# A change to a kernel

A Trainium2 kernel in raw Bass. Each change is traced through the code before it is run; then its result is given, and at the end why.

## The inputs

From the reference program:

~~~python
kernel_name = 'mk_flamingo_gated_d2_seqx_r4_b6da94'
~~~

The reference program's inputs, by name, type and shape:

~~~text
x: float32 [4, 512, 512]
ctx_2048: float32 [4, 512, 512]
mask_BxSxS2_ff0: float32 [4, 512, 512]
g_xattn: float32 [2]
g_ffn: float32 [2]
L0_ffn_w_r: float32 [512]
L0_ffn_b_r: float32 []
L0_ffn_w1: float32 [512, 2048]
L0_ffn_b1: float32 [2048]
L0_ffn_w2: float32 [2048, 512]
L0_ffn_b2: float32 [512]
L1_xattn_wq: float32 [512, 512]
L1_xattn_bq: float32 [512]
L1_xattn_wk: float32 [512, 512]
L1_xattn_bk: float32 [512]
L1_xattn_wv: float32 [512, 512]
L1_xattn_bv: float32 [512]
L1_xattn_wo: float32 [512, 512]
L1_xattn_bo: float32 [512]
L1_ffn_W1: float32 [2048, 512]
L1_ffn_W2: float32 [512, 2048]
~~~

## The kernel

This version passes the check below. Parts that the changes do not touch are left out, as marked.

~~~python
from contextlib import ExitStack
import concourse.bass as bass
from concourse import mybir
F32 = mybir.dt.float32
BF16 = mybir.dt.bfloat16
I32 = mybir.dt.int32
I16 = mybir.dt.int16
F32R = mybir.dt.float32r
FP8 = mybir.dt.float8e4
ALU = mybir.AluOpType
ACT = mybir.ActivationFunctionType
AX = mybir.AxisListType
P = 128
# ... lines 14 to 17 left out
ROUND = 1.5 * 2.0 ** 23
LOW = 2.0 ** 14
TURN = ROUND + LOW
# ... lines 21 to 23 left out
def rows(ap, b):
    return ap[b].rearrange("(t p) c -> p t c", p=P)
class Link:
    def __init__(self, eng, semaphore, per, b):
        self.eng, self.sem, self.per, self.b, self.count = eng, semaphore, per, b, 0
# ... lines 29 to 34 left out
def layer_norm_stats(dve, link, src, stats):
    for t in range(src.shape[1]):
        dve.bn_stats(stats[:, t, :], src[:, t, :]).then_inc(link.sem, 1)
        link.count += 1
# ... lines 39 to 60 left out
):
    with ExitStack() as ctx:
        sh = Shared()
        C = x.shape[2]
# ... lines 65 to 80 left out
def layer0(nc, sh, x, ctx_in, g_xattn, g_ffn, w_r, b_r, w1, b1, w2, b2, wq, wk, wv, wo, x_mid):
    B, S, C = x.shape
    DF = w1.shape[1]
    T = S // P
    CT_ = C // P
# ... lines 86 to 93 left out
    with ExitStack() as ctx:
# ... lines 95 to 101 left out
        def sem(name):
            return ctx.enter_context(nc.semaphore(name))
        K = 1024
        xn = sb("xn", [P, T, C])
# ... lines 106 to 125 left out
        stats = sb("stats", [P, T, 6])
# ... lines 127 to 163 left out
        x_loaded = sem("x_loaded")
# ... lines 165 to 173 left out
        ctxT_psum = sem("ctxT_psum")
# ... lines 175 to 205 left out
        with nc.Block() as block:
# ... lines 207 to 262 left out
            def _(act):
# ... lines 264 to 268 left out
                act.dma_start(b1_col[:, :], b1.rearrange("(f p) -> p f", p=P),
                              allow_slow_non_contiguous=True).then_inc(consts_loaded, 16)
# ... lines 271 to 454 left out
            def _(dve):
# ... lines 456 to 528 left out
                def whole_weights():
                    link = Link(dve, chain_w, 0, 0)
                    dve.wait_ge(xsel_psum, 4 * B)
                    for i in range(2):
# ... lines 533 to 538 left out
                        for t in range(CT_):
                            dve.tensor_scalar(w[:, t, :], w[:, t, :], sh.w_inv[:, i, t:t + 1], ROUND,
                                              ALU.mult, ALU.add).then_inc(link.sem, 1)
# ... lines 542 to 544 left out
                def feed_forward(b, more):
# ... lines 546 to 554 left out
                    for j in range(JT):
                        dve.wait_ge(osel_psum, b * JT + j + 1)
                        dve.tensor_tensor(osel[:, j, :], psum[j][:, :], b2_row[:, :], ALU.add).then_inc(osel_ready, 1)
# ... lines 558 to 561 left out
                    for t in range(T):
                        dve.wait_ge(ffn_psum, b * T + t + 1)
                        dve.scalar_tensor_tensor(xres[:, b, t, :], psum[4 + t][:, :], gate_f0, xres[:, b, t, :],
                                                 ALU.mult, ALU.add).then_inc(x2_ready, 1)
                dve.memset(primer[:, 0:1], 0.0).then_inc(x1_ready, 1)
                link = Link(dve, chain_a, CHAIN_A, 0)
                dve.wait_ge(x_loaded, 16)
# ... lines 569 to 580 left out
def layer1(nc, sh, x_mid, ctx_in, mask, bq, bk, bv, bo, bw1, bw2, out):
    B, S, C = x_mid.shape
    DF = bw1.shape[0]
    T = S // P
    CT_ = C // P
    FT = DF // P
    FQ = DF // 512
    HEADS = 16
    HD = C // HEADS
    HPG = P // HD
    GROUPS = HEADS // HPG
# ... lines 592 to 597 left out
    v_dram = nc.dram_tensor("v_dram", (B, S, C), F32, kind="Internal").ap()
    with ExitStack() as ctx:
# ... lines 600 to 606 left out
        def sem(name):
            return ctx.enter_context(nc.semaphore(name))
# ... lines 609 to 620 left out
        bq_col = sb("bq_col", [P, CT_])
        bk_col = sb("bk_col", [P, CT_])
# ... lines 623 to 631 left out
        bw_inv = sb("bw_inv", [P, 2])
# ... lines 633 to 635 left out
        xn = sb("xn2", [P, T, C])
        stats = sb("stats2", [P, T, 6])
# ... lines 638 to 642 left out
        rstd_q = sb("rstd_q", [P, T])
        shift_q = sb("shift_q", [P, T])
        scale_q = sb("scale_q", [P, T])
        inv_q = sb("inv_q", [P, T])
        held = sb("held", [P, 16])
        amax = sb("amax", [P, T])
        scale = sb("scale", [P, T])
# ... lines 650 to 657 left out
        vv = sb("vv", [P, T, C])
# ... lines 659 to 665 left out
        x_in = at("x_in2", [P, T, C], F32, x_at)
# ... lines 667 to 680 left out
        q_hi = at("q_hi", [P, CT_, S], F32R, xres_at)
# ... lines 682 to 687 stand in the diff
        bias_cols_loaded = sem("bias_cols_loaded")
# ... lines 689 to 700 left out
        bw_inv_ready = sem("bw_inv_ready")
        bw_rounded = sem("bw_rounded")
# ... lines 703 to 709 stand in the diff
        ctxT_lo_ready = sem("ctxT_lo_ready2")
        k_psum = sem("k_psum")
        k_hi_ready = sem("k_hi_ready")
        k_lo_ready = sem("k_lo_ready")
        k_saved = sem("k_saved")
        v_psum = sem("v_psum")
        v_ready = sem("v_ready")
        v_saved = sem("v_saved")
        rstd_q_ready = sem("rstd_q_ready")
        xnq_ready = sem("xnq_ready")
        inv_q_ready = sem("inv_q_ready")
        xnq_rounded = sem("xnq_rounded")
        sx_ready = sem("sx_ready")
        sxrow_psum = sem("sxrow_psum")
        sxrow_ready = sem("sxrow_ready")
        q_psum = sem("q_psum")
        q_scaled = sem("q_scaled")
        q_hi_ready = sem("q_hi_ready")
        q_lo_ready = sem("q_lo_ready")
        q_saved = sem("q_saved")
        x_loaded = sem("x_loaded2")
        m_loaded = sem("m_loaded")
        vv_loaded = sem("vv_loaded")
        k4_loaded = [sem(f"k4_loaded_{g}") for g in range(GROUPS)]
        q4_loaded = [sem(f"q4_loaded_{g}") for g in range(GROUPS)]
        chain2 = sem("chain2")
        qx_ready = sem("qx_ready")
        qxT_psum = sem("qxT_psum")
# ... lines 738 to 765 left out
        HG = 2 * GROUPS
        UH = UNITS // HG
        GU = UNITS // GROUPS
# ... lines 769 to 788 left out
        with nc.Block() as block:
            @block.gpsimd
            def _(pool):
                def save_keys(b):
                    pool.wait_ge(k_hi_ready, b * CT_ + CT_)
                    pool.wait_ge(k_lo_ready, b * CT_ + CT_)
                    for i, part in enumerate((k_hi, k_lo)):
                        pool.dma_start(k_dram[b, i].rearrange("(c p) s -> p c s", p=P),
                                       part[:, :, :].bitcast(F32)).then_inc(k_saved, 16)
                def save_values(b):
                    pool.wait_ge(v_ready, b * T + T)
                    pool.dma_start(rows(v_dram, b), v_out[b][:, :, :]).then_inc(v_saved, 16)
                def save_queries(b):
                    pool.wait_ge(q_hi_ready, b * CT_ + CT_)
                    pool.wait_ge(q_lo_ready, b * CT_ + CT_)
                    for i, part in enumerate((q_hi, q_lo)):
                        pool.dma_start(q_dram[b, i].rearrange("(c p) s -> p c s", p=P),
# ... lines 806 to 813 stand in the diff
                        pool.tensor_tensor(xres[:, t, :], xres[:, t, :], xn[:, t, :], ALU.add).then_inc(x3_ready, 1)
# ... lines 815 to 817 left out
            def _(sp):
# ... lines 819 to 825 stand in the diff
                                     k_dram[b, part, P * g:P * (g + 1), :].rearrange("(r d) s -> d r s", d=HD)
                                     ).then_inc(k4_loaded[g], 16)
                def load_queries(b, g):
                    for i, part in enumerate((0, 0, 1, 1)):
                        sp.dma_start(q4[HD * i:HD * (i + 1), HPG * g:HPG * (g + 1), :].bitcast(F32),
# ... lines 831 to 878 stand in the diff
                        sp.dma_start(x_in[:, :, :], rows(x_mid, b + 1)).then_inc(x_loaded, 16)
                        for g in range(GROUPS):
                            sp.wait_ge(score_psum, b * UNITS + GU * (g + 1))
                            sp.wait_ge(k_saved, 32 * (b + 2))
                            sp.wait_ge(q_saved, 32 * (b + 2))
                            load_keys(b + 1, g)
                            load_queries(b + 1, g)
                        sp.wait_ge(masked_ready, (b + 1) * UNITS)
                        sp.dma_start(m_in[:, :, :], rows(mask, b + 1)).then_inc(m_loaded, 16)
                        sp.wait_ge(av_psum, (b + 1) * HG)
                        sp.wait_ge(v_saved, 16 * (b + 2))
                        sp.dma_start(vv[:, :, :], rows(v_dram, b + 1)).then_inc(vv_loaded, 16)
                    sp.wait_ge(x_done, b * T + T + 1)
                    sp.dma_start(rows(out, b), xres[:, :, :]).then_inc(out_stored, 16)
                sp.wait_ge(out_stored, 16 * B + 1)
            @block.scalar
            def _(act):
# ... lines 896 to 899 left out
                def turned_context(b, tiles):
                    for c in tiles:
                        act.wait_ge(ctxT_psum, b * CT_ + c + 1)
                        act.copy(ctxT[b % 2][0][:, c, :], psum[CONTEXT_BANKS[c]][:, :]).then_inc(ctxT_hi_ready, 1)
                def magnitude(i, k):
                    n = 4 * i + k
                    act.wait_ge(bw_loaded[i][k], 16)
                    if n >= 2:
# ... lines 908 to 920 stand in the diff
                def key_highs(b, tiles):
                    for c in tiles:
                        act.wait_ge(k_psum, b * CT_ + c + 1)
                        if b and c == 0:
                            act.wait_ge(k_saved, 32 * b)
                        act.activation(k_hi[:, c, :], psum[c % 2][:, :], ACT.Identity,
                                       bias=bk_col[:, c:c + 1]).then_inc(k_hi_ready, 1)
# ... lines 928 to 939 stand in the diff
                        act.wait_ge(qxT_psum, 2 * n + i + 1)
                        act.activation(qxT[:, 2 * i:2 * i + 2, :], psum_i[banks[i]][:, :], ACT.Identity,
                                       bias=low_col[:, 0:1]).then_inc(qxT_ready, 1)
                def query_scales(b):
                    act.wait_ge(sxrow_psum, b + 1)
                    act.copy(sx_row[:, :], psum[7][:, :]).then_inc(sxrow_ready, 1)
                def query_highs(b):
                    for c in range(CT_):
                        act.wait_ge(q_scaled, b * CT_ + c + 1)
# ... lines 949 to 973 stand in the diff
                        u = s - LAG
                        if 0 <= u < UNITS and u % 2 == 1:
                            hg, r, nt = unit(u)
# ... lines 977 to 981 left out
                        if s < UNITS:
# ... lines 983 to 988 left out
                            act.activation(probs[:, u % 4, :], psum[u % SCORE_BANKS][:, :], ACT.Exp, scale=-1.0,
# ... lines 990 to 995 left out
                def hidden(b, t):
                    for f in range(FQ):
# ... lines 998 to 1000 left out
                        act.activation(hact[:, t % 3, 512 * f:512 * f + 512], psum[2 + f][:, :], ACT.Silu,
                                       scale=h_unit[:, t:t + 1]).then_inc(h_ready, 1)
                def round_hidden(b, t):
                    act.wait_ge(h_inv_ready, b + 1)
                    act.activation(hact[:, t % 3, :], hact[:, t % 3, :], ACT.Identity, scale=h_inv[:, t:t + 1],
                                   bias=turn_col[:, 0:1]).then_inc(h_rounding, 1)
                def hidden_turned(b, t, banks):
                    for i in banks:
                        act.wait_ge(hqT_psum, (b * T + t) * 2 + i + 1)
                        act.activation(hqT[:, t % 2, 8 * i:8 * i + 8, :], psum_i[i][:, :], ACT.Identity,
# ... lines 1011 to 1029 left out
                turned_context(0, range(CT_))
                act.wait_ge(linear_psum, 4 * CT_ + 1)
                act.copy(swo_row[:, :], psum[7][:, :]).then_inc(swo_ready, 1)
# ... lines 1033 to 1038 stand in the diff
                    batch(b)
            @block.tensor
            def _(pe):
# ... lines 1042 to 1046 left out
                def context(b, tiles):
                    pe.wait_ge(c_loaded, b * 16 + 16)
                    for c in tiles:
# ... lines 1050 to 1054 left out
                        mm.then_inc(ctxT_psum, 1)
                def keys(b, tiles):
                    for o in tiles:
                        if o >= 2:
                            pe.wait_ge(k_lo_ready, b * CT_ + o - 1)
                        for c in range(CT_):
                            if o == 0:
                                pe.wait_ge(ctxT_lo_ready, b * CT_ + c + 1)
                            mm = three(psum[o % 2][:, :], [p[:, c, o * P:(o + 1) * P] for p in wkT],
                                       [p[:, c, :] for p in ctxT[b % 2]], c == 0, c == CT_ - 1)
                        mm.then_inc(k_psum, 1)
# ... lines 1066 to 1074 left out
                def turn_rows(rounded, banks=(0, 1)):
                    for c in range(CT_):
                        for t in range(T):
                            mm = pe.transpose(psum_b[banks[c // 2]][:, (c % 2) * C + t * P:(c % 2) * C + (t + 1) * P],
                                              low_halves(rounded[:, t, c * P:(c + 1) * P]), ident_b[:, :])
                        if c % 2:
# ... lines 1081 to 1093 stand in the diff
                        if o >= 2:
# ... lines 1095 to 1098 left out
                        mm.then_inc(q_psum, 1)
# ... lines 1100 to 1107 stand in the diff
                        if n >= 3:
                            pe.wait_ge(bwT_ready[(n - 3) % 2], 4 * i + (n - 3) // 2 + 1)
                        for j in range(8):
                            if i == 0:
                                o = (j % 4) * C + (2 * half + j // 4) * P
                            else:
                                o = (8 * half + j) * P
# ... lines 1115 to 1138 stand in the diff
                    pe.matmul(psum[u % SCORE_BANKS][:, :], q4[:, h, nt * P:(nt + 1) * P], k4[:, h, :],
# ... lines 1140 to 1264 left out
                for i, (w, ready) in enumerate(((wk_in, wqT_ready), (wv_in, woT_ready))):
                    for c in range(CT_):
                        pe.wait_ge(ready, c + 1)
# ... lines 1268 to 1275 left out
                mm.then_inc(linear_psum, 1)
# ... lines 1277 to 1282 stand in the diff
                    batch(b)
            @block.vector
            def _(dve):
# ... lines 1286 to 1288 left out
                dve.memset(turn_col[:, :], TURN).then_inc(chain1, 1)
                dve.memset(low_col[:, :], -LOW).then_inc(chain1, 1)
                dve.tensor_scalar(swq_col[:, :], sh.w_scale[:, 0, :], Q_SCALE, None, ALU.mult).then_inc(chain1, 1)
# ... lines 1292 to 1303 left out
                def bw_unit(link, i):
                    dve.wait_ge(bw_sum_psum, i + 1)
                    link(dve.tensor_reduce(bw_sum[:, i:i + 1], psum[7][:, 0:4], AX.X, ALU.add))
# ... lines 1307 to 1318 stand in the diff
                def key_low(b, c):
                    dve.wait_ge(k_hi_ready, b * CT_ + c + 1)
                    dve.scalar_tensor_tensor(k_lo[:, c, :], psum[c % 2][:, :], bk_col[:, c:c + 1],
                                             k_hi[:, c, :].bitcast(F32), ALU.add, ALU.subtract).then_inc(k_lo_ready, 1)
                def biased_value(b, t):
                    if t == 0:
                        if 1 <= b <= 2:
                            dve.wait_ge(v_saved, 16 * b)
# ... lines 1327 to 1345 stand in the diff
                    dve.reciprocal(inv_q[:, :], scale_q[:, :]).then_inc(inv_q_ready, 1)
                    dve.memset(held[:, 9:10], 0.0).then_inc(sx_ready, 1)
                def scaled_queries(b):
                    dve.wait_ge(sxrow_ready, b + 1)
                    if b:
                        dve.wait_ge(q_saved, 32 * b)
                    for c in range(CT_):
                        dve.wait_ge(q_psum, b * CT_ + c + 1)
                        dve.scalar_tensor_tensor(q_raw[:, c, :], psum[(2, 3, 0, 1)[c]][:, :], swq_col[:, c:c + 1], sx_row[:, :],
                                                 ALU.mult, ALU.mult).then_inc(q_scaled, 1)
                def query_lows(b):
                    for c in range(CT_):
                        dve.wait_ge(q_hi_ready, b * CT_ + c + 1)
# ... lines 1359 to 1386 stand in the diff
                                          ALU.add).then_inc(qx_ready, 1)
                def mask_score(b, u):
# ... lines 1389 to 1394 left out
                    dve.tensor_tensor_reduce(bank[:, :], bank[:, :], m_in[:, nt, :], -1.0, LOWEST,
                                             ALU.add, ALU.min, neg_max[:, u:u + 1]).then_inc(masked_ready, 1)
# ... lines 1397 to 1400 left out
                def attend(b, link):
                    for s in range(STEPS):
                        if SCORE_BANKS <= s < UNITS:
                            mask_score(b, s)
                        if 8 <= s < 8 + T:
                            t = s - 8
                            dve.wait_ge(out_stored, b * 16 + 1)
                            if t == 0:
                                dve.wait_ge(x_loaded, b * 16 + 16)
                                dve.wait_ge(q_saved, 32 * B)
                            dve.scalar_tensor_tensor(xres[:, t, :], bo_row[:, :], gate_x1, x_in[:, t, :],
                                                     ALU.mult, ALU.add).then_inc(x_used, 1)
                        u = s - LAG
                        if 0 <= u < UNITS and u % 2 == 0:
# ... lines 1415 to 1428 left out
                        if hg is not None:
                            g, n0 = hg // 2, 2 * (hg % 2)
                            link.wait()
                            if hg == 0:
                                dve.wait_ge(v_saved, 16 * B)
                            dve.wait_ge(o_psum, b * HG + hg + 1)
                            dve.tensor_tensor(
                                xn[:, n0:n0 + 2, g * P:(g + 1) * P].rearrange("p t (r d) -> p t r d", r=HPG),
                                psum[6 + hg % 2][:, HALF:2 * HALF].rearrange("p (t r d) -> p t r d", t=2, r=HPG),
                                prob_inv[:, n0:n0 + 2, g * HPG:(g + 1) * HPG].unsqueeze(3).broadcast_to([P, 2, HPG, HD]),
                                ALU.mult).then_inc(o_ready, 1)
                def hidden_scales(b, t, link):
                    if t == 0:
                        for f in range(FQ):
                            dve.wait_ge(h_ready, b * T * FQ + f + 1)
                            dve.tensor_reduce(h_part[:, f:f + 1], hact[:, 0, 512 * f:512 * f + 512], AX.X, ALU.max,
                                              apply_absolute_value=True).then_inc(link.sem, 1)
                            link.count += 1
                        link.wait()
                        link(dve.tensor_reduce(h_amax[:, 0:1], h_part[:, :], AX.X, ALU.max))
                    else:
                        dve.wait_ge(h_ready, (b * T + t + 1) * FQ)
                        link(dve.tensor_reduce(h_amax[:, t:t + 1], hact[:, t % 3, :], AX.X, ALU.max,
                                               apply_absolute_value=True))
                    link(dve.tensor_scalar(h_scale[:, t:t + 1], h_amax[:, t:t + 1], BIT_EPS, 1.0 / QMAX,
                                           ALU.max, ALU.mult))
# ... lines 1455 to 1459 left out
                def round_hidden(t):
                    dve.tensor_scalar(hact[:, t % 3, :], hact[:, t % 3, :], h_inv[:, t:t + 1], TURN,
                                      ALU.mult, ALU.add).then_inc(hq_ready, 1)
                def row_scale(t, link):
                    link(dve.tensor_scalar(gscale[:, t:t + 1], h_scale[:, t:t + 1], bw_mean[:, 1:2], gate_f1,
                                           ALU.mult, ALU.mult))
                def hidden_turned(b, t):
                    dve.wait_ge(hqT_psum, (b * T + t) * 2 + 2)
                    dve.tensor_scalar(hqT[:, t % 2, 8:16, :], psum_i[1][:, :], -LOW, None, ALU.add).then_inc(hqT_dve_ready, 1)
                def residual(b, t):
                    dve.wait_ge(down_psum, b * T + t + 1)
                    dve.scalar_tensor_tensor(xres[:, t, :], psum[6 + t % 2][:, :], gscale[:, t:t + 1], xres[:, t, :],
                                             ALU.mult, ALU.add).then_inc(x_done, 1)
                def batch(b):
                    more = b + 1 < B
# ... lines 1475 to 1482 left out
                    def residual_stats(t):
                        dve.wait_ge(x3_ready, b * T + t + 1)
                        dve.bn_stats(stats[:, t, :], xres[:, t, :]).then_inc(link.sem, 1)
                        link.count += 1
                    for t in range(T):
                        dve.wait_ge(out_psum, b * T + t + 1)
                        dve.scalar_tensor_tensor(xn[:, t, :], psum[(2, 3, 0, 1)[t]][:, :], gscale[:, t:t + 1], swo_row[:, :],
                                                 ALU.mult, ALU.mult).then_inc(out_scaled, 1)
# ... lines 1491 to 1495 left out
                    for t in range(T):
                        dve.tensor_scalar(xn[:, t, :], xres[:, t, :], mv[:, t, 0:1], rstd[:, t:t + 1],
                                          ALU.subtract, ALU.mult).then_inc(link.sem, 1)
                        link.count += 1
                    link.wait()
                    link(dve.tensor_reduce(amax[:, :], xn[:, :, :], AX.X, ALU.max, apply_absolute_value=True))
                    link(dve.tensor_scalar(scale[:, :], amax[:, :], BIT_EPS, 1.0 / QMAX, ALU.max, ALU.mult))
                    link(dve.reciprocal(inv[:, :], scale[:, :]))
                    link(dve.tensor_scalar(h_unit[:, :], scale[:, :], bw_mean[:, 0:1], None, ALU.mult))
# ... lines 1505 to 1519 left out
                    if more:
                        mask_first_scores(b + 1)
                    residual(b, 3)
                    assert link.count == CHAIN2, link.count
# ... lines 1524 to 1535 stand in the diff
                    project(setup_link, b)
# ... lines 1537 to 1542 left out
def kernel(**inputs):
# ... lines 1544 to 1555 left out
    x_mid = nc.dram_tensor("x_mid_dram", shape, _mybir.dt.float32, kind="Internal").ap()
    out = nc.dram_tensor("out_0_dram", shape, _mybir.dt.float32, kind="ExternalOutput").ap()
    gated_decoder(nc, *args, x_mid, out)
    r = _run(nc, [arrays], core_ids=[0])
    return r.results[0]["out_0_dram"]
~~~

## The check

Each version is built for the chip and then run in the instruction-level simulator with its race detector on. The run must end, and the outputs must be finite and agree with the reference within bounds. A version can fail by a data race, a semaphore race, a deadlock, NaN or inf, wrong values, a read of memory that it has not written, or a refusal by the build. The simulator fills memory that was never written with NaN and refuses most reads of bytes that still belong to an earlier tile.

## Change 1, to the kernel above

~~~diff
--- before.py
+++ after.py
@@ -682,6 +682,7 @@
         q_lo = at("q_lo", [P, CT_, S], F32R, probs_at)
         q_raw = at("q_raw", [P, CT_, S], F32, probs_at)
         v_out = [m_in, m_in, m_in, xn]
+        x_rows = [xn, vv]
         BWC = FT * C // 4
         bw_in = at("bw_in", [P, 4, BWC], F32, k4_at)
         magnitudes = [at(f"magnitudes{k}", [P, BWC], BF16, bw2T_at + 4 * K * k) for k in range(2)]
@@ -703,7 +704,7 @@
         bw_clipped = sem("bw_clipped")
         bwT_psum = sem("bwT_psum")
         bwT_ready = [sem("bwT_ready_even"), sem("bwT_ready_odd")]
-        xq_loaded = sem("xq_loaded")
+        xq_loaded = [sem("xq_loaded_even"), sem("xq_loaded_odd")]
         c_loaded = sem("c_loaded2")
         ctxT_psum = sem("ctxT_psum2")
         ctxT_hi_ready = sem("ctxT_hi_ready2")
@@ -806,8 +807,8 @@
                                        part[:, :, :].bitcast(F32)).then_inc(q_saved, 16)
                 for b in range(B):
                     save_keys(b)
+                    save_queries(b)
                     save_values(b)
-                    save_queries(b)
                 def batch(b):
                     for t in range(T):
                         pool.wait_ge(out_scaled, b * T + t + 1)
@@ -819,7 +820,7 @@
                 def load_context(b):
                     sp.dma_start(c_in[:, :, :], rows(ctx_in, b)).then_inc(c_loaded, 16)
                 def load_rows(b):
-                    sp.dma_start(xn[:, :, :], rows(x_mid, b)).then_inc(xq_loaded, 16)
+                    sp.dma_start(x_rows[b % 2][:, :, :], rows(x_mid, b)).then_inc(xq_loaded[b % 2], 16)
                 def load_keys(b, g):
                     for i, part in enumerate((0, 1, 0, 1)):
                         sp.dma_start(k4[HD * i:HD * (i + 1), HPG * g:HPG * (g + 1), :].bitcast(F32),
@@ -831,48 +832,50 @@
                                      q_dram[b, part, P * g:P * (g + 1), :].rearrange("(r d) s -> d r s", d=HD)
                                      ).then_inc(q4_loaded[g], 16)
                 load_context(0)
+                load_rows(0)
+                sp.dma_start(bq_col[:, :], bq.rearrange("(c p) -> p c", p=P),
+                             allow_slow_non_contiguous=True).then_inc(bias_cols_loaded, 16)
+                sp.dma_start(bk_col[:, :], bk.rearrange("(c p) -> p c", p=P),
+                             allow_slow_non_contiguous=True).then_inc(bias_cols_loaded, 16)
                 for k in range(4):
                     sp.dma_start(bw_in[:, k, :].rearrange("p (t c) -> p t c", t=FT // 4),
                                  bw1[BWC // C * P * k:BWC // C * P * (k + 1), :].rearrange("(t p) c -> p t c", p=P)
                                  ).then_inc(bw_loaded[0][k], 16)
-                    if k == 0:
-                        load_rows(0)
-                        sp.dma_start(bq_col[:, :], bq.rearrange("(c p) -> p c", p=P),
-                                     allow_slow_non_contiguous=True).then_inc(bias_cols_loaded, 16)
-                        sp.dma_start(bk_col[:, :], bk.rearrange("(c p) -> p c", p=P),
-                                     allow_slow_non_contiguous=True).then_inc(bias_cols_loaded, 16)
+                    if k == 1:
+                        sp.wait_ge(ctxT_psum, CT_)
+                        load_context(1)
+                        load_rows(1)
                 sp.dma_start(bv_row[:, :], bv.partition_broadcast(P)).then_inc(bias_rows_loaded, 16)
                 sp.dma_start(bo_row[:, :], bo.partition_broadcast(P)).then_inc(bias_rows_loaded, 16)
-                sp.wait_ge(ctxT_psum, CT_)
-                load_context(1)
                 sp.wait_ge(sh.x2_stored, 16 * B)
                 sp.wait_ge(qxT_psum, 2)
-                load_rows(1)
+                load_rows(2)
                 sp.wait_ge(ctxT_psum, 2 * CT_)
                 load_context(2)
                 sp.wait_ge(qxT_psum, 4)
-                load_rows(2)
+                load_rows(3)
+                sp.wait_ge(ctxT_psum, 3 * CT_)
+                load_context(3)
                 for k in range(4):
                     sp.wait_ge(bwT_psum, 2 * k + 2)
                     sp.dma_start(bw_in[:, k, :], bw2[P * k:P * (k + 1), :]).then_inc(bw_loaded[1][k], 16)
-                sp.wait_ge(ctxT_psum, 3 * CT_)
-                load_context(3)
-                sp.wait_ge(qxT_psum, 6)
-                load_rows(3)
                 sp.wait_ge(v_saved, 3 * 16)
                 sp.dma_start(m_in[:, :, :], rows(mask, 0)).then_inc(m_loaded, 16)
+                sp.wait_ge(qxT_psum, 8)
                 sp.dma_start(vv[:, :, :], rows(v_dram, 0)).then_inc(vv_loaded, 16)
                 sp.wait_ge(k_saved, 32)
                 sp.wait_ge(q_saved, 32)
+                load_queries(0, 0)
+                load_queries(0, 1)
+                sp.wait_ge(ctxT_psum, 4 * CT_)
+                sp.dma_start(x_in[:, :, :], rows(x_mid, 0)).then_inc(x_loaded, 16)
                 sp.wait_ge(bwT_psum, 16)
-                for g in range(GROUPS):
-                    load_keys(0, g)
-                    if g < 2:
-                        load_queries(0, g)
+                load_keys(0, 0)
+                load_keys(0, 1)
                 sp.wait_ge(v_psum, B * T)
                 for g in range(2, GROUPS):
+                    load_keys(0, g)
                     load_queries(0, g)
-                sp.dma_start(x_in[:, :, :], rows(x_mid, 0)).then_inc(x_loaded, 16)
                 for b in range(B):
                     if b + 1 < B:
                         sp.wait_ge(x_used, b * T + T)
@@ -908,13 +911,13 @@
                         act.wait_ge(magnitude_ready, n - 1)
                     act.activation(magnitudes[n % 2][:, :], bw_in[:, k, :], ACT.Abs,
                                    accum_out=bw_part[:, i, k:k + 1]).then_inc(magnitude_ready, 1)
-                def round_chunks(i):
+                def round_chunks(i, tiles):
                     act.wait_ge(bw_inv_ready, i + 1)
-                    for k in range(4):
+                    for k in tiles:
                         act.activation(bw_in[:, k, :], bw_in[:, k, :], ACT.Identity, scale=bw_inv[:, i:i + 1],
                                        bias=turn_col[:, 0:1]).then_inc(bw_rounded, 1)
-                def turned_bw(i):
-                    for n in range(1, 8, 2):
+                def turned_bw(i, tiles):
+                    for n in tiles:
                         act.wait_ge(bwT_psum, 8 * i + n + 1)
                         act.activation(bwT_half(i, n), bwT_bank(i, n), ACT.Identity,
                                        bias=low_col[:, 0:1], saturate=False).then_inc(bwT_ready[1], 1)
@@ -928,12 +931,12 @@
                 def normed_queries(b):
                     act.wait_ge(rstd_q_ready, b + 1)
                     for t in range(T):
-                        act.activation(xn[:, t, :], xn[:, t, :], ACT.Identity, scale=rstd_q[:, t:t + 1],
+                        act.activation(x_rows[b % 2][:, t, :], x_rows[b % 2][:, t, :], ACT.Identity, scale=rstd_q[:, t:t + 1],
                                        bias=shift_q[:, t:t + 1]).then_inc(xnq_ready, 1)
                 def rounded_queries(b):
                     act.wait_ge(inv_q_ready, b + 1)
                     for t in range(T):
-                        act.activation(xn[:, t, :], xn[:, t, :], ACT.Identity, scale=inv_q[:, t:t + 1],
+                        act.activation(x_rows[b % 2][:, t, :], x_rows[b % 2][:, t, :], ACT.Identity, scale=inv_q[:, t:t + 1],
                                        bias=turn_col[:, 0:1]).then_inc(xnq_rounded, 1)
                 def turned_rows(n, banks=(0, 1)):
                     for i in range(2):
@@ -949,25 +952,47 @@
                         act.activation(q_hi[:, c, :], q_raw[:, c, :], ACT.Identity,
                                        bias=bq_col[:, c:c + 1]).then_inc(q_hi_ready, 1)
                 def project(b):
-                    normed_queries(b)
-                    key_highs(b, range(2))
-                    if b == 0:
-                        magnitude(0, 0)
+                    more = b + 1 < B
+                    key_highs(b, range(1))
+                    if b == 2:
+                        turned_bw(0, (1,))
                     rounded_queries(b)
+                    key_highs(b, range(1, 2))
+                    if b == 2:
+                        turned_bw(0, (3, 5))
                     key_highs(b, range(2, 3))
+                    if b == 2:
+                        turned_bw(0, (7,))
                     query_scales(b)
                     turned_rows(b, (2, 3))
+                    if b == 3:
+                        round_chunks(1, (0,))
                     key_highs(b, range(3, CT_))
+                    if b == 3:
+                        round_chunks(1, (1,))
+                    query_highs(b)
+                    if b == 3:
+                        turned_bw(1, (1, 3, 5, 7))
                     if b % 2 == 0:
-                        for k in range(1 if b == 0 else 0, 4):
-                            magnitude(b // 2, k)
-                    query_highs(b)
-                    if b % 2:
-                        turned_bw(b // 2)
-                    if b + 1 < B:
-                        turned_context(b + 1, range(CT_))
+                        magnitude(b // 2, 0)
+                    if b == 1:
+                        round_chunks(0, (0, 1))
+                    if more:
+                        turned_context(b + 1, range(2))
                     if b % 2 == 0:
-                        round_chunks(b // 2)
+                        magnitude(b // 2, 1)
+                    if more:
+                        normed_queries(b + 1)
+                    if b % 2 == 0:
+                        magnitude(b // 2, 2)
+                    if b == 1:
+                        round_chunks(0, (2,))
+                    if more:
+                        turned_context(b + 1, range(2, CT_))
+                    if b % 2 == 0:
+                        magnitude(b // 2, 3)
+                    if b == 1:
+                        round_chunks(0, (3,))
                 def attend(b):
                     act.wait_ge(q_saved, 32 * B)
                     for s in range(STEPS):
@@ -1033,6 +1058,7 @@
                 act.wait_ge(bias_cols_loaded, 32)
                 act.mul(bq_col[:, :], bq_col[:, :], Q_SCALE).then_inc(bq_ready, 1)
                 act.wait_ge(bq_ready, 1)
+                normed_queries(0)
                 for b in range(B):
                     project(b)
                 for b in range(B):
@@ -1081,13 +1107,15 @@
                             mm.then_inc(qxT_psum, 1)
                 def query_rows(b):
                     pe.wait_ge(sx_ready, b + 1)
+                    if b % 2:
+                        pe.wait_ge(bw_inv_ready, b // 2 + 1)
                     for t in range(T):
                         mm = pe.transpose(psum[7][:, t * P:(t + 1) * P], scale_q[:, t:t + 1].to_broadcast([P, P]), ident[:, :])
                     mm.then_inc(sxrow_psum, 1)
                     if b:
                         pe.wait_ge(v_ready, b * T)
                     pe.wait_ge(xnq_rounded, b * T + T)
-                    turn_rows(xn, (2, 3))
+                    turn_rows(x_rows[b % 2], (2, 3))
                 def queries(b):
                     pe.wait_ge(qxT_ready, b * 2 + 2)
                     for o in range(CT_):
@@ -1100,8 +1128,8 @@
                 def bw_sums(i):
                     pe.wait_ge(magnitude_ready, 4 * i + 4)
                     pe.matmul(psum[7][:, 0:4], ones[:, :], bw_part[:, i, :], start=True, stop=True).then_inc(bw_sum_psum, 1)
-                def turn_bw(i):
-                    for n in range(8):
+                def turn_bw(i, tiles):
+                    for n in tiles:
                         k, half = divmod(n, 2)
                         if half == 0:
                             pe.wait_ge(bw_clipped, 4 * i + k + 1)
@@ -1115,24 +1143,33 @@
                             mm = pe.transpose(psum_b[4 + n % 3][:, j * P:(j + 1) * P], low_halves(bw_in[:, k, o:o + P]),
                                               ident_b[:, :])
                         mm.then_inc(bwT_psum, 1)
-                    for ready in bwT_ready:
-                        pe.wait_ge(ready, 4 * i + 4)
                 def project(b):
                     if b:
                         pe.wait_ge(q_scaled, b * CT_)
-                    keys(b, range(3))
+                    keys(b, range(1))
+                    if b % 2:
+                        pe.wait_ge(sxrow_ready, b)
+                        bw_sums(b // 2)
+                    if b == 2:
+                        turn_bw(0, range(3))
+                    keys(b, range(1, 2))
+                    if b == 2:
+                        turn_bw(0, range(3, 6))
+                    keys(b, range(2, 3))
+                    if b == 2:
+                        turn_bw(0, range(6, 8))
                     query_rows(b)
                     keys(b, range(3, CT_))
                     queries(b)
-                    if b % 2:
-                        turn_bw(b // 2)
                     for t in range(T):
                         values(b, t)
+                        if b == 2 and t == 0:
+                            for ready in bwT_ready:
+                                pe.wait_ge(ready, 4)
                         if b + 1 < B:
                             context(b + 1, (t,))
-                    if b % 2 == 0:
-                        pe.wait_ge(sxrow_ready, b + 1)
-                        bw_sums(b // 2)
+                        else:
+                            turn_bw(1, range(3 * t, min(3 * t + 3, 8)))
                 def score(b, u):
                     hg, r, nt = unit(u)
                     h = (hg // 2) * HPG + r
@@ -1277,6 +1314,8 @@
                 pe.wait_ge(swo_ready, 1)
                 for b in range(B):
                     project(b)
+                for ready in bwT_ready:
+                    pe.wait_ge(ready, 8)
                 pe.wait_ge(v_ready, B * T)
                 first_scores(0)
                 for b in range(B):
@@ -1307,12 +1346,16 @@
                     link(dve.tensor_scalar(bw_mean[:, i:i + 1], bw_sum[:, i:i + 1], 1.0 / (DF * C), BIT_EPS,
                                            ALU.mult, ALU.max))
                     dve.reciprocal(bw_inv[:, i:i + 1], bw_mean[:, i:i + 1]).then_inc(bw_inv_ready, 1)
+                    dve.wait_ge(bw_inv_ready, i + 1)
+                def round_chunk(link, i, k):
+                    link(dve.tensor_scalar(bw_in[:, k, :], bw_in[:, k, :], bw_inv[:, i:i + 1], TURN, ALU.mult, ALU.add))
                 def clip_chunk(i, k):
-                    dve.wait_ge(bw_rounded, 4 * i + k + 1)
+                    if i == 0 or k < 2:
+                        dve.wait_ge(bw_rounded, 4 * i + k + 1)
                     dve.tensor_scalar(bw_in[:, k, :], bw_in[:, k, :], TURN + 1.0, TURN - 1.0,
                                       ALU.min, ALU.max).then_inc(bw_clipped, 1)
-                def turned_bw(i):
-                    for n in range(0, 8, 2):
+                def turned_bw(i, tiles):
+                    for n in tiles:
                         dve.wait_ge(bwT_psum, 8 * i + n + 1)
                         dve.tensor_scalar(bwT_half(i, n), bwT_bank(i, n), -LOW, None, ALU.add,
                                           saturate=False).then_inc(bwT_ready[0], 1)
@@ -1327,19 +1370,19 @@
                         if b == 0:
                             dve.wait_ge(bias_rows_loaded, 32)
                         if b == 3:
-                            dve.wait_ge(qxT_psum, 2 * B)
+                            dve.wait_ge(qxT_psum, 2 * B - 2)
                     dve.wait_ge(v_psum, b * T + t + 1)
                     dve.tensor_tensor(v_out[b][:, t, :], psum[2 + t % 2][:, :], bv_row[:, :], ALU.add).then_inc(v_ready, 1)
                 def query_stats(link, b):
-                    dve.wait_ge(xq_loaded, 16 * (b + 1))
-                    layer_norm_stats(dve, link, xn, stats)
+                    dve.wait_ge(xq_loaded[b % 2], 16 * (b // 2 + 1))
+                    layer_norm_stats(dve, link, x_rows[b % 2], stats)
                 def query_root(link, b):
                     layer_norm_root(dve, link, stats, mv, var, rstd_q, nr_a, nr_b)
                     dve.scalar_tensor_tensor(shift_q[:, :], mv[:, :, 0], -1.0, rstd_q[:, :],
                                              ALU.mult, ALU.mult).then_inc(rstd_q_ready, 1)
                 def query_scales(link, b):
                     dve.wait_ge(xnq_ready, b * T + T)
-                    link(dve.tensor_reduce(amax[:, :], xn[:, :, :], AX.X, ALU.max, apply_absolute_value=True))
+                    link(dve.tensor_reduce(amax[:, :], x_rows[b % 2][:, :, :], AX.X, ALU.max, apply_absolute_value=True))
                     if b:
                         dve.wait_ge(sxrow_psum, b)
                     link(dve.tensor_scalar(scale_q[:, :], amax[:, :], 1.0 / QMAX, W8_EPS, ALU.mult, ALU.max))
@@ -1359,28 +1402,42 @@
                         dve.scalar_tensor_tensor(q_lo[:, c, :], q_raw[:, c, :], bq_col[:, c:c + 1],
                                                  q_hi[:, c, :].bitcast(F32), ALU.add, ALU.subtract).then_inc(q_lo_ready, 1)
                 def project(link, b):
+                    more = b + 1 < B
                     query_scales(link, b)
-                    for c in range(CT_):
-                        key_low(b, c)
-                        if b % 2 and c < 2:
-                            clip_chunk(b // 2, c)
+                    key_low(b, 0)
+                    if b % 2:
+                        bw_unit(link, b // 2)
+                    if b == 2:
+                        turned_bw(0, (0, 2))
+                    key_low(b, 1)
+                    if b == 2:
+                        turned_bw(0, (4,))
+                    key_low(b, 2)
+                    if b == 2:
+                        turned_bw(0, (6,))
+                    if b == 3:
+                        round_chunk(link, 1, 2)
+                        round_chunk(link, 1, 3)
+                    if more:
+                        query_stats(link, b + 1)
+                    key_low(b, 3)
                     scaled_queries(b)
-                    if b % 2:
-                        clip_chunk(b // 2, 2)
-                        clip_chunk(b // 2, 3)
+                    if b == 3:
+                        clip_chunk(1, 0)
                     query_lows(b)
-                    if b % 2:
-                        turned_bw(b // 2)
+                    if b == 3:
+                        for k in range(1, 4):
+                            clip_chunk(1, k)
                     for t in range(T):
                         biased_value(b, t)
-                        if b + 1 < B:
+                        if more:
                             context_low(b + 1, t)
-                            if t == 2:
-                                query_stats(link, b + 1)
-                    if b % 2 == 0:
-                        bw_unit(link, b // 2)
-                    if b + 1 < B:
-                        query_root(link, b + 1)
+                            if t == 0:
+                                query_root(link, b + 1)
+                            if b == 1:
+                                clip_chunk(0, t)
+                        elif t < 2:
+                            turned_bw(1, (4 * t, 4 * t + 2))
                 def quantize():
                     for t in range(T):
                         dve.tensor_scalar(xn[:, t, :], xn[:, t, :], inv[:, t:t + 1], TURN, ALU.mult,
@@ -1524,12 +1581,12 @@
                 setup_link = Link(dve, chain1, 0, 0)
                 setup_link.count = 3
                 setup_link.wait()
-                query_stats(setup_link, 0)
                 split_lows(0, wkT)
                 split_lows(1, wvT)
-                query_root(setup_link, 0)
                 for c in range(CT_):
                     context_low(0, c)
+                query_stats(setup_link, 0)
+                query_root(setup_link, 0)
                 dve.wait_ge(bias_cols_loaded, 32)
                 dve.wait_ge(bq_ready, 1)
                 for b in range(B):
~~~

### Trace

1. Hunks in order.
   - `x_rows = [xn, vv]`; `xq_loaded` becomes two semaphores.
   - Pool: `save_queries` precedes `save_values`.
   - SP: `load_rows` targets `x_rows[b % 2]`. Loads and waits are reordered, touching xn, vv, c_in, bw_in, m_in, q4, k4 and x_in.
   - Act: `round_chunks` and `turned_bw` take tile lists; `project` is re-interleaved; `normed_queries(0)` moves ahead of the loop.
   - PE: `turn_bw` is split (banks 4 to 6), `bw_sums` moves to odd b (bank 7), and the trailing `bwT_ready` waits move.
   - DVE: adds `round_chunk`; moves `bw_unit`, clips, stats and root; the batch 3 wait becomes `2 * B - 2`.

2. Who overwrites xn and vv? Rows 0 and 2 use xn; rows 1 and 3 use vv.
   - `load_rows(2)` follows `qxT_psum` 2, when batch 0's transposes have finished.
   - `load_rows(3)` follows 4, when batch 1's have.
   - `biased_value(3, 0)` writes xn after `qxT_psum` 6. Batch 2, xn's last row user, ends at 6, so the smaller number is right.
   - The v_dram load into vv waits for 8, the end of batch 3.
   
   In-place norming of row b+1 waits on `rstd_q_ready`, which comes after its stats.

3. Load counts: `query_stats` waits `16 * (b // 2 + 1)`, giving 16, 16, 32, 32 on even, odd, even, odd. The second load on each semaphore is issued only after the first was consumed. No foreign increment can meet a wait.

4. Does row 1 read x_mid too soon? `load_rows(1)` now precedes `sp.wait_ge(sh.x2_stored, 16 * B)`. Row 0 was already loaded ahead of it, so something earlier covers at least part of x_mid. Layer 0's store lines are left out, so whether row 1 has landed is not decidable here. This remains an exposure. Rows 2 and 3 stay behind the wait.

5. Bank 7. `bw_sums(0)` runs in `project(1)` after `sxrow_ready` 1, so Act has copied row 0 out. It needs `magnitude_ready` 4, which Act reaches at the end of `project(0)`. `query_rows(1)` then waits `bw_inv_ready` 1, so `bw_unit` has read the bank before the new transposes. For b=3 the numbers are `sxrow_ready` 3, `magnitude_ready` 8 and `bw_inv_ready` 2. DVE reaches `bw_unit` after `key_low(b, 0)`, and PE issues `bw_sums` right after key tile 0, so there is no cycle.

6. Banks 4 to 6 in batch 2. `keys(2, range(1))` waits for all `ctxT_lo_ready` up to 12, so the context banks are drained before `turn_bw(0, range(3))`.
   - n=3 waits for even count 1 (n=0), n=4 for odd 1 (n=1), n=5 for even 2 (n=2).
   - DVE supplies 0 and 2 after `key_low(2, 0)`; Act supplies 1 after `key_highs(2, 0)`.
   - n=6 needs odd 2 (n=3), which Act does after key tile 1. n=7 needs even 3 (n=4), which DVE does after `key_low(2, 1)`.
   
   `keys(2, 2)` needs `k_lo_ready` 9, also available. Before `context(3, (0,))` PE waits for 4 on both, so the banks are free.

7. Batch 3: turn tiles 0..2, 3..5, 6..7 and an empty range follow the four values.
   - DVE after value 0 does n=0 and 2; after value 1 it does 4 and 6, needing `bwT_psum` 15.
   - Tile 6 follows `values(3, 2)`, which needs bank 2 freed by value 0, already done. Tile 7 needs n=4, already produced.
   - Act is by then in `turned_bw(1, (1, 3, 5, 7))`.
   
   The final wait for 8 on both counters precedes `first_scores(0)`. No deadlock.

8. Rounding of weight 0. Act in `project(1)` rounds 0 and 1, turns context 0 and 1, norms row 2, rounds 2, turns context 2 and 3, then rounds 3. DVE at t=0 issues `context_low(2, 0)`, `query_root(2)` and clip 0. At t=2 it needs context tile 2, which Act reaches after `rstd_q_ready` 3, set at t=0. Clip 3 needs `bw_rounded` 4, the last item. The order is consistent.

9. Weight 1: Act rounds chunks 0 and 1 (`bw_rounded` 5, 6); DVE rounds 2 and 3 through `link(...)`. `clip_chunk` waits 5 and 6 only for k below 2. The VectorE page of the Trainium skill warns that a same-engine read-after-write needs a semaphore. For `bw_inv`, the added `dve.wait_ge(bw_inv_ready, i + 1)` is that wait. For chunks 2 and 3, `Link`'s call body is left out. Other chained calls, such as `link(dve.tensor_reduce(amax...` followed by a reader of amax, use it as increment and wait.

10. bw2 chunks load after `bwT_psum` 2k+2, now produced in `project(2)`. Magnitudes for i=1 come after `query_highs(2)`, with SP earlier needing only `qxT_psum` 4 and `ctxT_psum` 12, both from `project(1)`. No cycle there. The magnitudes buffers at `bw2T_at` are finished before `turned_bw(1)` writes that area.

11. SP's early loads. In `project(0)`, `load_context(1)` waits `ctxT_psum` 4, raised by the setup context. bw chunks 2 and 3 follow and are needed only late in `project(0)`. m_in is loaded after `v_saved` 48; batch 3's values go to xn. `load_keys` still follows `bwT_psum` 16, when bw_in at `k4_at` is dead.

12. `load_queries(0, 0)` and `(0, 1)` now run after `qxT_psum` 8 rather than after `bwT_psum` 16. PE still has `keys(3, 3)` and `queries(3)` ahead at that count. If q4's first half overlaid wkT or the query weights, this would race. The line placing q4 is left out. Groups 2 and 3 still wait `v_psum`, which shows that the halves are treated differently. x_in follows `ctxT_psum` 16, suited to an overlay on c_in, also unseen.

13. Setup: DVE does `context_low(0, c)`, then stats and root; Act does `turned_context(0)`, the swo copy, the bias multiply and `normed_queries(0)`. Of Act's own work, Act's wait on `rstd_q_ready` 1 needs only what is earlier. `query_scales(b)` waits `xnq_ready` before rstd_q or amax is rewritten. No cycle.

14. Weighing: the printed waits close every bank, chunk and row-buffer hazard, with counts that match the rescheduling. The exposures are the early `load_rows(1)` and the early q4 load, both resting on unseen lines; if either fails, it is a race. The riskiest printed access is the vv reuse, closed by `sp.wait_ge(qxT_psum, 8)`. The forecast is a pass.

Verdict before the run: it passes the check (chance of passing: 66 in 100).

### Result

The version failed with a semaphore race.

~~~text
SemaphoreRace: Pool (I-3065) increments semaphore 187:v_saved from 48 to 64 and is not ordered after SP (I-3131)'s wait for it >= 48, which can be met by Pool (I-3055) (incremented it to 48) and also by this update: on hardware the wait may pass after either.
~~~

## Trying a fix

SP waits for `v_saved` >= 48, the three saves of batches 0 to 2, before it loads `m_in`. The message says that the fourth save, 48 to 64, is ordered neither after that wait nor after the increment to 48. `biased_value` waits for `v_saved` only at b 1 and 2, so for 16 and 32; at b 3 it waits for `qxT_psum`. The 48 was likely covered indirectly: `save_queries(2)` followed `save_values(2)` on Pool's queue, and `scaled_queries(3)` waits for `q_saved` 96 before value 3 exists. The swap in Pool's loop puts the queries first, so 96 says nothing about the third value save. It is enough that the fourth save follows the third's completion. A wait in `save_values` supplies it directly and keeps the new order.

~~~diff
--- before.py
+++ after.py
@@ -799,4 +799,6 @@
                 def save_values(b):
                     pool.wait_ge(v_ready, b * T + T)
+                    if b:
+                        pool.wait_ge(v_saved, 16 * b)
                     pool.dma_start(rows(v_dram, b), v_out[b][:, :, :]).then_inc(v_saved, 16)
                 def save_queries(b):
~~~

Pool now issues save b only after `v_saved` holds 16 * b, so 48 to 64 is ordered after every increment that SP's wait counted. The waits need only earlier Pool saves, so they close no cycle. `k_saved` and `q_saved` already have such waits on Act and DVE. The remaining risk is a fault hidden behind this one: the early `load_queries(0, 0)` or the early `load_rows(1)`, both resting on left-out placements and stores. Chance of passing: 79 in 100.

The patched version passed the check.

The passing run confirms that the added wait closes the reported race; the patched version was not run on a chip. The patch cures the fault and keeps the swap, giving up only the overlap of save 3 with save 2. At b 1 and 2 the wait repeats what `if 1 <= b <= 2:` already orders through `v_ready`; widening that DVE branch would be another place. The message says only "is not ordered after SP (I-3131)'s wait"; that the increment to 48 does not order it either follows from the rule, not from its words. What covered 48 before the change is a reading marked likely.

## Why change 1 failed

An increment that a `>=` wait did not count is safe when it is ordered after the wait or after the increments that the wait counted; the increment to 64 was neither. The Trainium skill's DMA page agrees: when two DMAs in flight share a semaphore, the later one's early engine increments can fill the earlier one's count. Before the change, Pool's queue order and DVE's wait on the queries' save likely supplied that order.

On hardware the result could be wrong. SP could load the mask into m_in while save 2 still reads m_in (`v_out = [m_in, m_in, m_in, xn]`), corrupting v_dram. How often this would happen was not measured.

The trace in hindsight. Step 1 listed "`save_queries` precedes `save_values`", but no later step examined that swap. Step 11 then wrote "m_in is loaded after `v_saved` 48; batch 3's values go to xn". It checked only the buffer and assumed that a count of 48 means save 2 has finished. Step 3 asked the right question, "No foreign increment can meet a wait", only of `xq_loaded`.

The printed code was enough to raise the doubt: `dve.wait_ge(v_saved, 16 * b)` stops at b = 2, and no printed wait takes its place for save 3.

Step 14's "the printed waits close every bank, chunk and row-buffer hazard" is therefore false for m_in, and its list of exposures, the early `load_rows(1)` and the early q4 load, leaves out the one that failed. The patched version does not touch the possible faults of steps 4 and 12, and its simulator run reported neither.

To carry over. When the order of DMAs on a queue changes, check for each wait on a counting semaphore that something still orders every increment it does not count after the wait itself or after the increments that it counts. That order may have come through a wait on another DMA that used to follow the counted one.
